# Gated linear attention layer followed by a top-2 mixture of experts

A Trainium2 kernel in raw Bass, and a series of changes to it. Each change is traced through the code, then its result is given.

The kernel runs gated linear attention over 16 tiles of 128 tokens, then routes each token to two of E = 8 experts. The gpsimd engine scatters token rows into the DRAM tensor `rows`, where expert e owns `CAP` = 2176 rows that are first filled from `pad_row`. The sync engine gathers blocks of 128 rows into the 13 buffers of `xg` for 39 slots; the first `EARLY` = 13 slots are blocks already full after ten tiles, and the rest wait for all tiles. The tensor, scalar and vector engines run each slot's two expert layers, and gpsimd scatters the weighted results to `results`, from which the final normalized output is made. Every engine has its own instruction stream in one block, and counted semaphores order all exchanges between them.

## The inputs

The reference program's inputs, by name, type and shape:

~~~text
L0_attn_x: float32 [1, 2048, 128]
L0_attn_Wq: float32 [128, 128]
L0_attn_Wk: float32 [128, 128]
L0_attn_Wv: float32 [128, 256]
L0_attn_Wg: float32 [128, 256]
L0_attn_Wgk1: float32 [128, 16]
L0_attn_Wgk2: float32 [16, 128]
L0_attn_bgk2: float32 [128]
L0_attn_Wo: float32 [256, 128]
L0_attn_g_norm_weight: float32 [64]
L0_ffn_Wr: float32 [128, 8]
L0_ffn_br: float32 [8]
L0_ffn_W1: float32 [8, 128, 512]
L0_ffn_b1: float32 [8, 512]
L0_ffn_W2: float32 [8, 512, 128]
L0_ffn_b2: float32 [8, 128]
~~~

## The kernel

This version passes the check below. Parts that the changes do not touch are left out, as marked.

~~~python
from contextlib import ExitStack
import concourse.bass as bass
from concourse import mybir
F32 = mybir.dt.float32
BF16 = mybir.dt.bfloat16
I32 = mybir.dt.int32
U32 = mybir.dt.uint32
ACT = mybir.ActivationFunctionType
ALU = mybir.AluOpType
AX_X = mybir.AxisListType.X
P = 128
HEADS = 4
EPS = 1e-5
GATE_NORMALIZER = 16.0
GROUP = 512
SAFE = 64.0
TOP = 2
FT = 2
AHEAD = 10
IDLE_PRODUCTS = 3
HELD = 13
W1S = 3
LOWER = 3
EARLY_TILES = 10
def build(nc, x, Wq, Wk, Wv, Wg, Wgk1, Wgk2, bgk2, Wo, g_norm, Wr, br, W1, b1, W2, b2, out):
    _, N, D = x.shape
    R = Wgk1.shape[1]
    DV = Wv.shape[1]
    E = Wr.shape[1]
    H = W1.shape[2]
    dk = P // HEADS
    dv = DV // HEADS
    T = N // P
    NG = N // GROUP
    TG = GROUP // P
    MID = P // 2 - 1
    HC = H // P
    DVC = DV // P
    NB = T // 2
    CAP = N + P
    ROW = D + 2
    SLOTS = (TOP * N - E) // P + E
    EARLY = (TOP * P * EARLY_TILES - E * (P - 1) + P - 1) // P
    EARLY_BATCHES = EARLY_TILES // 2
# ... lines 45 to 47 left out
    rows = nc.dram_tensor("expert_rows", [E * CAP, ROW], F32, kind="Internal").ap()
    results = nc.dram_tensor("expert_results", [TOP * N, D], F32, kind="Internal").ap()
    results_tok = results.rearrange("(p j k) d -> p j (k d)", p=P, k=TOP)
    with ExitStack() as ctx:
        def sb(name, shape, dt=F32):
            return ctx.enter_context(nc.sbuf_tensor(name, shape, dt))
        def sem(name):
            return ctx.enter_context(nc.semaphore(name))
# ... lines 56 to 67 left out
        b1_in = sb("b1_in", [E * HC, P])
        b1_sb = sb("b1_sb", [P, E * HC])
        w2_sb = sb("w2_sb", [P, E, HC * D])
        b2_sb = sb("b2_sb", [P, E, D])
        ident = sb("ident", [P, P])
        causal = sb("causal", [P, P])
        keep = sb("keep", [P, P], I32)
        before = sb("before", [P, P])
        before_count = sb("before_count", [P, P], BF16)
        ones_count = sb("ones_count", [P, P], BF16)
        head_pick = sb("head_pick", [P, HEADS])
        block_ones = sb("block_ones", [P, P])
        seg = sb("seg", [P, GROUP])
        eps_sb = sb("eps_sb", [P, 1])
        expert_id = sb("expert_id", [P, E])
        expert_row = sb("expert_row", [P, E])
        slot_id = sb("slot_id", [P, SLOTS])
        pad_row = sb("pad_row", [P, ROW])
        xT = sb("xT", [P, N])
        wgk1T = sb("wgk1T", [R, P])
        wgk = sb("wgk", [P, P])
        wo_sb = sb("wo_sb", [P, DVC, D + E])
        centre = sb("centre", [P, P])
        wrc = sb("wrc", [P, E])
        early = sb("cum_and_q", [P, 2, N])
        cum, qT = early[:, 0, :], early[:, 1, :]
        w1_sb = early[:, :, :].rearrange("p a n -> p (a n)")
        assert E * H == 2 * N
        kT = sb("kT", [P, N])
        gT = sb("gT", [P, N])
        dist = sb("dist", [P, 2, GROUP])
        eq = sb("eq", [P, 2, GROUP])
        ek = sb("ek", [P, 2, GROUP])
        rest = sb("rest", [P, T])
        hop = sb("hop", [P, T])
        carry = sb("carry", [P, T])
        qm = sb("qm", [P, N])
# ... lines 105 to 121 left out
        rstd = sb("rstd", [P, 2, 1])
        xr = sb("xr", [P, T, TOP, ROW])
        score = sb("score", [P, T, E])
        top8 = sb("top8", [P, T, 8])
# ... lines 126 to 145 left out
        pair_slot = sb("pair_slot", [P, 1])
        in_slot = sb("in_slot", [P, SLOTS])
        table = sb("table", [1, 2, SLOTS], I32)
        xg = sb("xg", [P, HELD, ROW])
        w1_buf = [km[:, n * H:(n + 1) * H] for n in range(W1S)]
        xgT, yb = (kT[:, 3 * D * n:3 * D * (n + 1)].rearrange("p (u d) -> p u d", d=D) for n in range(2))
# ... lines 152 to 164 left out
        worst = sb("worst", [1, 1])
        wide_flag = sb("wide_flag", [1, 1], I32)
        decay, outer, states, q_states = qm, km, qc, qc
        v_col = xr[:, :, 0, 0:D].rearrange("p t (h k) -> p t h k", k=dk)
        v_heads = v_sb[:, :, :].rearrange("p t (h v) -> p t h v", v=dv)
        psum = ctx.enter_context(nc.psum_tensor("psum", [P, 8, 512], F32))
# ... lines 171 to 180 left out
        s_seed = sem("constants_zeroed")
        s_const = sem("constants_made")
        s_dinit = sem("vector_buffers_set")
        s_job = sem("projection_in_psum")
# ... lines 185 to 225 left out
        s_woT_bank = sem("output_weights_transposed")
        s_woT = sem("output_weights_transposed_copied")
        s_wrc = sem("centred_router_copied")
        s_wol = sem("output_to_logit_weights_done")
        s_score = sem("score_kept")
        s_top = sem("top8_found")
        s_topat = sem("top_indices_found")
        s_hot = sem("one_hot_done")
        s_sofar = sem("running_hits_done")
        s_egap = sem("exp_gap_done")
        s_log_sum = sem("log_weight_sum_done")
        s_w1st = sem("first_weight_done")
        s_weight = sem("weights_done")
        s_place0 = sem("places_taken")
        s_placed = sem("places_picked")
        s_slot = sem("slots_done")
        s_xcopy = sem("second_rows_copied")
        s_pad = sem("rows_padded")
        s_scat_early = sem("early_rows_scattered")
        s_scat_late = sem("late_rows_scattered")
        s_pair = sem("pair_constant")
        s_early_count = sem("early_counts_in_psum")
        s_early_pos = sem("early_positions_in_psum")
        s_early_entries = sem("early_entries_in_psum")
        s_early_step = sem("early_table_step")
        s_early_table = sem("early_table_done")
        s_late_pos = sem("late_positions_in_psum")
        s_late_entries = sem("late_entries_in_psum")
        s_late_step = sem("late_table_step")
        s_late_table = sem("late_table_done")
        s_xg = [sem(f"rows_gathered{u}") for u in range(HELD)]
        s_w1 = sem("w1_loaded")
        s_w1_slot = sem("w1_copied_for_slot")
        s_gt = sem("rows_transposed")
        s_gT = sem("rows_transposed_copied")
        s_ha = sem("hidden_lower_in_psum")
        s_hb = sem("hidden_upper_in_psum")
# ... lines 263 to 288 left out
        def emptied(i):
            engine = jobs[i][2]
            return (s_jact if engine == "act" else s_jdve), sum(j[2] == engine for j in jobs[:i + 1])
        def bank_of(kind, g):
            return bank[at[kind, g] % 8]
        n_act = sum(j[2] == "act" for j in jobs)
        n_dve = len(jobs) - n_act
        def tiles(ap):
            return ap.rearrange("p (n c) -> p n c", c=P)
        def wide(ap, n):
            return ap.unsqueeze(2).to_broadcast([ap.shape[0], ap.shape[1], n])
        V_STEPS = 5 + 2 * NG
        V_END = 1 + dv * V_STEPS
        AGE_O, AGE_GATE, AGE_OUT, AGE_ROW, AGE_PLACE = 1, 2, 3, 4, 4
        ROUNDS = T + AGE_PLACE
        def factor_round(g):
            return (TG - 1) * (g - 1)
        def scaled(t):
            return 1 + max(0, t - TG + 1)
        groups_begun = {factor_round(g): g for g in range(1, NG)}
        groups_ended = {factor_round(g) + 1: g for g in range(1, NG)}
        def at_age(i, age):
            return i - age if 0 <= i - age < T else None
        def batch_at(i, lag):
            t = i - lag
            return t // 2 if 0 <= t < T and t % 2 else None
        EARLY_ROUND = T
        FIRST_ROWS = ROUNDS - 2
        assert EARLY_ROUND >= 2 * EARLY_BATCHES + AGE_PLACE
        def out_bank(i):
            return bank[4 + 2 * (i % 2)]
        def hot_of(b):
            return pile[:, b, 1:1 + 2 * TOP, :].rearrange("p (t k) e -> p t k e", k=TOP)
        def expert_of(engine, i):
            return engine.value_load(table[0:1, 0, i:i + 1], min_val=0, max_val=E - 1)
        block = ctx.enter_context(nc.Block())
        @block.sync
        def _(sp):
            for g in range(NG):
                sp.dma_start(x_sb[:, g * TG:(g + 1) * TG, 0:D], x_tok[:, g * TG:(g + 1) * TG, :]).then_inc(s_x[g], 16)
            sp.dma_start(wv_sb[:, :], Wv).then_inc(s_vgw, 16)
            sp.dma_start(wg_sb[:, :], Wg).then_inc(s_vgw, 16)
            sp.dma_start(wo_in[:, :, :], Wo.rearrange("(c p) d -> p c d", p=P)).then_inc(s_wo, 16)
            for c in range(P // dv):
                sp.dma_start(gnorm_sb[c * dv:(c + 1) * dv, :], g_norm.rearrange("(p a) -> p a", a=1)).then_inc(s_wo, 16)
            sp.wait_ge(s_const, 4)
            for e in range(E):
                sp.dma_start(rows[e * CAP:(e + 1) * CAP, :].rearrange("(n p) c -> p n c", p=P),
                             pad_row[:, :].unsqueeze(1).to_broadcast([P, CAP // P, ROW])).then_inc(s_pad, 16)
            sp.dma_start(w2_sb[:, :, :].rearrange("p e (j d) -> p e j d", d=D),
                         W2.rearrange("e (j p) d -> p e j d", p=P)).then_inc(s_w2, 16)
            sp.dma_start(b2_sb[:, :, :], b2.partition_broadcast(P)).then_inc(s_w2, 16)
            sp.wait_ge(s_qm, NG)
            for x in range(E):
                sp.dma_start(w1_sb[:, x * H:(x + 1) * H], W1[x, :, :]).then_inc(s_w1, 16)
            def gather(i):
                u = i % HELD
                if i == 0:
                    sp.wait_ge(s_early_table, 2)
                elif i == EARLY:
                    sp.wait_ge(s_late_table, 2)
                r = sp.value_load(table[0:1, 1, i:i + 1], min_val=0, max_val=E * CAP - P)
                if i == 0:
                    sp.wait_ge(s_scat_early, 16 * TOP * EARLY_TILES)
                elif i == EARLY:
                    sp.wait_ge(s_scat_late, 16 * TOP * (T - EARLY_TILES))
                if i >= HELD:
                    sp.wait_ge(s_out[(i - HELD) % AHEAD], ((i - HELD) // AHEAD + 1) * 16)
                sp.dma_start(xg[:, u, :], rows[bass.ds(r, P), :]).then_inc(s_xg[u], 16)
            for i in range(SLOTS):
                gather(i)
            for u in range(AHEAD):
                sp.wait_ge(s_out[u], 16 * len(range(u, SLOTS, AHEAD)))
            for g in range(T // FT):
                sp.dma_start(ysum[:, g * FT:(g + 1) * FT, :], results_tok[:, g * FT:(g + 1) * FT, :]).then_inc(s_ysum[g], 16)
            for g in range(T // FT):
                sp.wait_ge(s_result_even, g + 1)
                sp.wait_ge(s_result_odd, g + 1)
                sp.dma_start(out_rows[:, g * FT:(g + 1) * FT, :], result[:, g * FT:(g + 1) * FT, :]).then_inc(s_stored, 16)
            sp.wait_ge(s_stored, 16 * (T // FT))
        @block.gpsimd
        def _(pool):
            pool.memset(ident[:, :], 0.0).then_inc(s_seed, 1)
            pool.memset(causal[:, :], 1.0).then_inc(s_seed, 1)
            pool.memset(before[:, :], 1.0).then_inc(s_seed, 1)
            pool.memset(head_pick[:, :], 0.0).then_inc(s_seed, 1)
            pool.memset(block_ones[:, :], 0.0).then_inc(s_seed, 1)
            pool.memset(pad_row[:, :], 0.0).then_inc(s_seed, 1)
            n = [0]
            def const(ins):
                n[0] += 1
                ins.then_inc(s_const, 1)
                pool.wait_ge(s_const, n[0])
            pool.wait_ge(s_seed, 6)
            const(pool.affine_select(out=ident[:, :], in_=ident[:, :], compare_op=ALU.not_equal, fill=1.0,
# ... lines 384 to 388 left out
            def count_up(ap, pattern, base, channel):
                const(pool.iota(ap, pattern=pattern, base=base, channel_multiplier=channel,
                                allow_small_or_imprecise_dtypes=True))
            count_up(pad_row[:, ROW - 1:ROW].bitcast(U32), [[1, 1]], TOP * N, 1)
            for h in range(HEADS):
                const(pool.memset(head_pick[h * dk:(h + 1) * dk, h:h + 1], 1.0))
            for c in range(P // dv):
                const(pool.memset(block_ones[c * dv:(c + 1) * dv, c * dv:(c + 1) * dv], 1.0))
            count_up(expert_id[:, :], [[1, E]], 0, 0)
            count_up(expert_row[:, :], [[CAP, E]], 0, 0)
            count_up(pair_id[:, :], [[1, 1]], 0, 1)
            count_up(slot_id[:, :], [[1, SLOTS]], 0, 0)
            count_up(xr[:, :, :, ROW - 1].bitcast(U32), [[TOP * P, T], [1, TOP]], 0, TOP)
            pool.wait_ge(s_job, at["xT", NG - 1] + 1)
            pool.tensor_scalar(x_sb[:, :, 0:D], x_sb[:, :, 0:D], 0.5, None, ALU.mult).then_inc(s_xhalf, 1)
            def scale_first_k():
                pool.wait_ge(s_eq, 2)
                pool.tensor_tensor(km[:, 0:GROUP], kT[:, 0:GROUP], ek[:, 0, :], ALU.mult).then_inc(s_km, 1)
            def scale_k(t):
                g, u = t // TG, t % TG
                c = slice(t * P, (t + 1) * P)
                if u == 0:
                    pool.wait_ge(s_eq, 2 * (g + 1))
                pool.tensor_tensor(km[:, c], kT[:, c], ek[:, g % 2, u * P:(u + 1) * P], ALU.mult).then_inc(s_km, 1)
            scale_first_k()
            def gate_over_rms(t):
                pool.wait_ge(s_rr, t + 1)
                if t >= 2:
                    pool.wait_ge(s_og, t - 1)
                pool.tensor_tensor(rgate[:, t % 2, :, :], rrms[:, t % 2, :, :], gate[:, :, t * P:(t + 1) * P],
                                   ALU.mult).then_inc(s_rg, 1)
            def scatter_rows(t):
                for k in range(TOP):
                    pool.indirect_dma_start(out=rows[:, :], in_=xr[:, t, k, :], in_offset=None,
                                            out_offset=bass.IndirectOffsetOnAxis(ap=slot[:, t, k:k + 1], axis=0)
                                            ).then_inc(s_scat_early if t < EARLY_TILES else s_scat_late, 16)
            pool.wait_ge(s_jact, n_act)
            for i in range(ROUNDS + 2):
                t = at_age(i, AGE_GATE)
                if t is not None:
                    gate_over_rms(t)
                if TG <= i + 2 < T:
                    scale_k(i + 2)
                b = batch_at(i, AGE_PLACE + 1)
                if b is not None:
                    pool.wait_ge(s_slot, b + 1)
                    pool.wait_ge(s_weight, b + 1)
                    pool.wait_ge(s_xcopy, 2 * (b + 1))
                    if b == 0:
                        pool.wait_ge(s_pad, 16 * E)
                    scatter_rows(2 * b)
                b = batch_at(i, AGE_PLACE + 2)
                if b is not None:
                    scatter_rows(2 * b + 1)
            def scatter_results(i):
                u, r = i % AHEAD, i % HELD
                pool.wait_ge(s_xg[r], (i // HELD + 1) * 16)
                if i >= AHEAD:
                    pool.wait_ge(s_out[u], (i // AHEAD) * 16)
                pool.wait_ge(s_yw, i + 1)
                pool.indirect_dma_start(out=results[:, :], in_=yw[:, u, :], in_offset=None,
                                        bounds_check=TOP * N - 1, oob_is_err=False,
                                        out_offset=bass.IndirectOffsetOnAxis(ap=xg[:, r, ROW - 1:ROW].bitcast(U32), axis=0)
                                        ).then_inc(s_out[u], 16)
            for i in range(SLOTS):
                scatter_results(i)
            for g in range(T // FT):
                t = slice(g * FT, (g + 1) * FT)
                pool.wait_ge(s_ysum[g], 16)
                pool.tensor_tensor(acc[:, t, :], ysum[:, t, 0:D], ysum[:, t, D:2 * D], ALU.add).then_inc(s_acc, 1)
        @block.scalar
        def _(act):
# ... lines 461 to 477 left out
            def take_qk(g):
                c = slice(g * GROUP, (g + 1) * GROUP)
                act.wait_ge(s_job, at["q", g] + 1)
                act.activation(qT[:, c], bank_of("q", g)[:, :], ACT.Copy, scale=float(dk) ** -0.5).then_inc(s_jact, 1)
                act.wait_ge(s_job, at["k", g] + 1)
                act.activation(kT[:, c], bank_of("k", g)[:, :], ACT.Copy).then_inc(s_jact, 1)
# ... lines 484 to 504 left out
            act.wait_ge(s_flag, 1)
            too_wide = act.value_load(wide_flag[0:1, 0:1], min_val=0, max_val=1)
            with act.If(too_wide):
                act.wait_ge(s_qm, 1)
# ... lines 509 to 519 left out
            def copy_kmT(t):
                act.activation(kmT[:, t % 2, :], bank[6][:, 0:P], ACT.Copy).then_inc(s_kmT, 1)
            def carry_q(t):
                if t == 1:
                    act.wait_ge(s_carry, 1)
                act.wait_ge(s_qm, t // TG + 1)
                act.activation(qc[:, t * P:(t + 1) * P], qm[:, t * P:(t + 1) * P], ACT.Copy, scale=carry[:, t:t + 1]).then_inc(s_qc, 1)
            def copy_wrc():
                act.activation(wrc[:, :], bank[6][:, P:P + E], ACT.Copy).then_inc(s_wrc, 1)
            def copy_row(t):
                act.wait_ge(s_x1, t + 1)
                act.activation(xr[:, t, 1, 0:D], xr[:, t, 0, 0:D], ACT.Copy).then_inc(s_xcopy, 1)
# ... lines 532 to 539 left out
            def square_o(t):
                act.wait_ge(s_o, t + 1)
                act.activation(sq[:, t % 2, :, :], bank[4 + t % 2][:, 0:DV].rearrange("p (c t) -> p c t", t=P),
                               ACT.Square).then_inc(s_sq, 1)
# ... lines 544 to 552 left out
            def copy_rows(i):
                h = i % 3
                act.wait_ge(s_gt, i + 1)
                if i >= 3:
                    act.wait_ge(s_hb, i - 2)
                act.activation(xgT[:, h, :], bank[5][:, 0:P], ACT.Copy, scale=2.0).then_inc(s_gT, 1)
            def hidden_lower(i):
                h = i % 3
                if i == 0:
                    act.wait_ge(s_early_table, 2)
                elif i == EARLY:
                    act.wait_ge(s_late_table, 2)
                e = expert_of(act, i)
# ... lines 566 to 568 left out
                for n in range(LOWER):
                    act.activation(hT[:, h, n, :], bank[2 * (i % 2)][:, n * P:(n + 1) * P], ACT.Relu,
                                   bias=b1_sb[:, bass.ds(e * HC + n, 1)]).then_inc(s_hTa, 1)
            def act_step(i):
                hidden_lower(i)
                if i + 2 < SLOTS:
                    copy_rows(i + 2)
            for i in range(ROUNDS):
# ... lines 577 to 596 left out
            def normalize_odd(g):
                n = g * FT + 1
                act.wait_ge(s_fshift, g + 1)
                act.activation(result[:, n, :], acc[:, n, :], ACT.Identity, bias=fshift[:, g:g + 1],
                               scale=frstd[:, n:n + 1]).then_inc(s_result_odd, 1)
# ... lines 602 to 611 left out
        def _(dve):
# ... lines 613 to 620 left out
            dve.memset(seg[:, 0::P], 0.0).then_inc(s_dinit, 1)
            dve.wait_ge(s_const, 3)
            dve.tensor_copy(before_count[:, :], before[:, :]).then_inc(s_dinit, 1)
            dve.tensor_copy(keep[:, :], causal[:, :]).then_inc(s_dinit, 1)
            def take_xT(g):
                dve.wait_ge(s_job, at["xT", g] + 1)
                dve.tensor_copy(xT[:, g * GROUP:(g + 1) * GROUP], bank_of("xT", g)).then_inc(s_jdve, 1)
            def take_z(g):
                dve.wait_ge(s_job, at["z", g] + 1)
                if g == 0:
                    dve.wait_ge(s_gatew, 48)
                dve.tensor_scalar(zb[:, g * GROUP:(g + 1) * GROUP], bank_of("z", g), bgk2_sb[:, 0:1], None,
                                  ALU.add).then_inc(s_jdve, 1)
            take_xT(0)
            dve.wait_ge(s_job, at["wgk1T", 0] + 1)
# ... lines 636 to 643 left out
            def take_v(g):
                dve.wait_ge(s_job, at["v", g] + 1)
                dve.tensor_copy(v_sb[:, 2 * g:2 * g + 2, :], bank_of("v", g).rearrange("p (t v) -> p t v", v=DV)).then_inc(s_jdve, 1)
            def log_decays(g):
# ... lines 648 to 654 left out
                if g == 0:
                    dve.wait_ge(s_dinit, 10)
                dve.tensor_tensor_scan(cum[:, c], seg[:, :], gT[:, c], 0.0, ALU.mult, ALU.add).then_inc(s_cum, 1)
                dve.wait_ge(s_cum, g + 1)
                dve.tensor_tensor(rest[:, t], cg[:, :, P - 1], cg[:, :, MID], ALU.subtract).then_inc(s_rest, 1)
# ... lines 660 to 669 left out
            def scale_q(g):
                c = slice(g * GROUP, (g + 1) * GROUP)
                dve.wait_ge(s_eq, 2 * g + 1)
                if g == 0:
                    dve.wait_ge(s_jact, emptied(at["k", NG - 1])[1])
                dve.tensor_tensor(qm[:, c], qT[:, c], eq[:, g % 2, :], ALU.mult).then_inc(s_qm, 1)
# ... lines 676 to 681 left out
            dve.wait_ge(s_rest, NG)
            dve.tensor_tensor(hop[:, 1:T], rest[:, 0:T - 1], tiles(cum[:, :])[:, 1:T, MID], ALU.add).then_inc(s_hop, 1)
            scale_q(0)
            dve.wait_ge(s_span, 2 * NG)
# ... lines 686 to 693 left out
            dve.tensor_scalar(wo_sb[:, :, 0:D], wo_in[:, :, :], gnorm_sb[:, 0:1], 0.5, ALU.mult, ALU.mult).then_inc(s_wo2, 1)
            dve.tensor_scalar(centre[:, :], ident[:, :], -1.0 / D, None, ALU.add).then_inc(s_centre, 1)
            pair_step = [0]
            def pair_const(ins):
                pair_step[0] += 1
                ins.then_inc(s_pair, 1)
                dve.wait_ge(s_pair, pair_step[0])
            dve.wait_ge(s_const, 15)
            pair_const(dve.tensor_reduce(pair_pick[:, :], ident[:, :].rearrange("p (n e) -> p e n", e=E), AX_X, ALU.add))
            pair_const(dve.tensor_tensor(pair_pick_id[:, :], pair_pick[:, :], expert_id[:, :], ALU.mult))
            pair_const(dve.tensor_reduce(pair_value[:, 0:1], pair_pick_id[:, :], AX_X, ALU.add))
            pair_const(dve.tensor_tensor(pair_n[:, :], pair_id[:, :], pair_value[:, 0:1], ALU.subtract))
            pair_const(dve.tensor_scalar(pair_first[:, :], pair_n[:, :], float(P // E), None, ALU.mult))
            pair_const(dve.tensor_scalar(pair_next[:, :], pair_first[:, :], float(P), None, ALU.add))
            pair_const(dve.tensor_scalar(pair_value[:, 1:2], pair_value[:, 0:1], float(CAP), float(P - CAP), ALU.mult, ALU.add))
            pair_const(dve.tensor_tensor(pair_value[:, 1:2], pair_value[:, 1:2], pair_first[:, :], ALU.add))
            dve.wait_ge(s_flag, 1)
            too_wide = dve.value_load(wide_flag[0:1, 0:1], min_val=0, max_val=1)
            with dve.If(too_wide):
                with dve.Fori(0, dv) as v:
                    turn = v * V_STEPS + 1
                    dve.wait_ge(s_turn, turn)
                    dve.tensor_scalar(v_col, v_heads[:, :, :, bass.ds(v, 1)].to_broadcast([P, T, HEADS, dk]),
                                      1.0, None, ALU.mult).then_inc(s_turn, 1)
                    for g in range(NG):
# ... lines 719 to 721 left out
                    dve.wait_ge(s_turn, turn + 2 + NG)
                    dve.tensor_tensor_scan(states[:, :], decay[:, :], outer[:, :], 0.0, ALU.mult, ALU.add).then_inc(s_turn, 1)
                    for g in range(NG):
                        c = slice(g * GROUP, (g + 1) * GROUP)
                        dve.wait_ge(s_turn, turn + 3 + NG + g)
                        dve.tensor_tensor(q_states[:, c], qT[:, c], states[:, c], ALU.mult).then_inc(s_turn, 1)
                    dve.wait_ge(s_turn, turn + 4 + 2 * NG)
                    dve.tensor_scalar(v_heads[:, :, :, bass.ds(v, 1)].rearrange("p t h a -> p t (h a)"),
                                      bank[4][:, 0:T * HEADS].rearrange("p (t h) -> p t h", h=HEADS),
                                      1.0, None, ALU.mult).then_inc(s_turn, 1)
# ... lines 732 to 740 left out
            def mask_scores(t):
                dve.wait_ge(s_a, t + 1)
                if t >= 2:
                    dve.wait_ge(s_o, t - 1)
                dve.copy_predicated(aT[:, t % 2, :, :], keep[:, :].unsqueeze(1).to_broadcast([P, HEADS, P]),
                                    psum[:, 0:HEADS, 0:P]).then_inc(s_aT, 1)
            def residual(t):
                if t == 0:
                    dve.wait_ge(s_xhalf, 1)
                dve.tensor_tensor(res[:, t % 2, :], bank[7][:, 256:256 + D + E], x_sb[:, t, :], ALU.add).then_inc(s_res, 1)
            def update_state(t):
                if t >= 2:
# ... lines 753 to 755 left out
                else:
                    dve.wait_ge(s_state, t)
                    dve.scalar_tensor_tensor(state[:, t % 2, :], state[:, (t - 1) % 2, :], carry[:, t:t + 1],
                                             bank[7][:, 0:DV], ALU.mult, ALU.add).then_inc(s_state, 1)
            def take_score(t):
                b = t % 2
                dve.wait_ge(s_rstd, t + 1)
                dve.scalar_tensor_tensor(score[:, t, :], res[:, b, D:D + E], rstd[:, b, :], br_sb[:, :], ALU.mult,
                                         ALU.add).then_inc(s_score, 1)
            def take_stats(t):
                dve.wait_ge(s_res, t + 1)
                dve.bn_stats(stats[:, t % 2, :], res[:, t % 2, 0:D]).then_inc(s_st, 1)
            def mean_var(t):
                dve.wait_ge(s_st, t + 1)
                if t >= 2:
                    dve.wait_ge(s_x1, t - 1)
                dve.bn_aggr(mv[:, t % 2, :], stats[:, t % 2, :]).then_inc(s_mv, 1)
            def gate_o(t):
                dve.wait_ge(s_rg, t + 1)
                dve.tensor_tensor(ogT[:, t % 2, :, :], bank[4 + t % 2][:, 0:DV].rearrange("p (c t) -> p c t", t=P),
                                  rgate[:, t % 2, :, :], ALU.mult).then_inc(s_og, 1)
            def normalize(t):
                b = t % 2
                dve.wait_ge(s_rstd, t + 1)
                dve.tensor_scalar(xr[:, t, 0, 0:D], res[:, b, 0:D], mv[:, b, 0:1], rstd[:, b, :],
                                  ALU.subtract, ALU.mult).then_inc(s_x1, 1)
            def copy_woT():
                dve.wait_ge(s_woT_bank, 1)
                dve.tensor_copy(res[:, :, 0:D], bank[7][:, 256:256 + DVC * D].rearrange("p (c d) -> p c d", d=P)).then_inc(s_woT, 1)
            def take_logit_weights():
                dve.tensor_scalar(wo_sb[:, :, D:D + E], bank[7][:, 256:256 + DVC * E].rearrange("p (c e) -> p c e", e=E), 2.0, None,
                                  ALU.mult).then_inc(s_wol, 1)
            def find_max(b):
                dve.wait_ge(s_score, 2 * b + 2)
                for t in (2 * b, 2 * b + 1):
                    dve.max(top8[:, t, :], score[:, t, :]).then_inc(s_top, 1)
            def find_index(b):
                dve.wait_ge(s_top, 2 * b + 2)
                for t in (2 * b, 2 * b + 1):
                    dve.max_index(top_at[:, t, :], top8[:, t, :], score[:, t, :]).then_inc(s_topat, 1)
            def one_hot(b):
                tt = slice(2 * b, 2 * b + 2)
                dve.wait_ge(s_topat, 2 * b + 2)
                dve.tensor_tensor(hot_of(b), expert_id[:, :].unsqueeze(1).unsqueeze(1).to_broadcast([P, 2, TOP, E]),
                                  top_at[:, tt, 0:TOP].unsqueeze(3).to_broadcast([P, 2, TOP, E]), ALU.is_equal).then_inc(s_hot, 1)
            def count_hits(b):
                dve.wait_ge(s_hot, b + 1)
                if b:
                    dve.wait_ge(s_sofar, b)
                with nc.allow_low_precision(reason="counts up to the number of tiles are exact"):
                    dve.tensor_reduce(pile[:, b + 1, 0, :], pile[:, b, :, :].rearrange("p r e -> p e r"), AX_X, ALU.add).then_inc(s_sofar, 1)
            def weigh(b):
                tt = slice(2 * b, 2 * b + 2)
                dve.wait_ge(s_w1st, b + 1)
                dve.tensor_tensor(xr[:, tt, 1, D], egap[:, tt], xr[:, tt, 0, D], ALU.mult).then_inc(s_weight, 1)
            def take_places(b):
                tt = slice(2 * b, 2 * b + 2)
                dve.tensor_tensor(place[:, tt, :], bank[7][:, 400:400 + 2 * E].rearrange("p (t e) -> p t e", e=E),
                                  expert_row[:, :].unsqueeze(1).to_broadcast([P, 2, E]), ALU.add).then_inc(s_place0, 1)
            def pick_places(b):
                tt = slice(2 * b, 2 * b + 2)
                dve.wait_ge(s_place0, b + 1)
                dve.tensor_tensor(placed[:, tt, :, :], hot_of(b), place[:, tt, :].unsqueeze(2).to_broadcast([P, 2, TOP, E]),
                                  ALU.mult).then_inc(s_placed, 1)
            def sum_places(b):
                tt = slice(2 * b, 2 * b + 2)
                dve.wait_ge(s_placed, b + 1)
                with nc.allow_low_precision(reason="one whole number and zeros"):
                    dve.tensor_reduce(slot[:, tt, :], placed[:, tt, :, :], AX_X, ALU.add).then_inc(s_slot, 1)
            early_step, late_step = [0], [0]
            def early_chain(ins):
                early_step[0] += 1
                ins.then_inc(s_early_step, 1)
                dve.wait_ge(s_early_step, early_step[0])
            def late_chain(ins):
                late_step[0] += 1
                ins.then_inc(s_late_step, 1)
                dve.wait_ge(s_late_step, late_step[0])
            def early_pairs():
                dve.wait_ge(s_early_count, 1)
                early_chain(dve.tensor_tensor(pair_counts[:, :], bank[3][:, 0:E], pair_pick[:, :], ALU.mult))
                early_chain(dve.tensor_reduce(pair_count[:, :], pair_counts[:, :], AX_X, ALU.add))
                early_chain(dve.tensor_tensor(pair_full[:, :], pair_count[:, :], pair_next[:, :], ALU.is_ge))
            def early_slots():
                dve.wait_ge(s_early_pos, 1)
                early_chain(dve.tensor_copy(pair_slot[:, :], bank[3][:, E:E + 1]))
                early_chain(dve.tensor_scalar(in_slot[:, 0:EARLY], slot_id[:, 0:EARLY], pair_slot[:, 0:1], pair_full[:, 0:1],
                                              ALU.is_equal, ALU.mult))
                early_chain(dve.tensor_scalar(pair_taken[:, :], pair_slot[:, :], float(EARLY), pair_full[:, 0:1], ALU.is_lt, ALU.mult))
            def early_table():
                dve.wait_ge(s_early_entries, 1)
                for k, base in enumerate((0, CAP - P)):
                    dve.tensor_scalar(table[:, k, 0:EARLY], bank[3][0:1, 64 * (k + 1):64 * (k + 1) + EARLY], float(base), None,
                                      ALU.add).then_inc(s_early_table, 1)
            def late_pairs():
                late_chain(dve.tensor_tensor(pair_counts[:, :], bank[7][:, 432:432 + E], pair_pick[:, :], ALU.mult))
                late_chain(dve.tensor_reduce(pair_count[:, :], pair_counts[:, :], AX_X, ALU.add))
                late_chain(dve.tensor_tensor(pair_used[:, :], pair_count[:, :], pair_first[:, :], ALU.is_gt))
                late_chain(dve.tensor_tensor(pair_late[:, :], pair_used[:, :], pair_taken[:, :], ALU.subtract))
            def late_slots():
                dve.wait_ge(s_late_pos, 1)
                late_chain(dve.tensor_copy(pair_slot[:, :], bank[7][:, 440:441]))
                late_chain(dve.tensor_scalar(in_slot[:, EARLY:SLOTS], slot_id[:, 0:SLOTS - EARLY], pair_slot[:, 0:1], pair_late[:, 0:1],
                                             ALU.is_equal, ALU.mult))
            def late_table():
                dve.wait_ge(s_late_entries, 1)
                for k, base in enumerate((0, CAP - P)):
                    dve.tensor_scalar(table[:, k, EARLY:SLOTS], bank[7][0:1, 64 * k:64 * k + SLOTS - EARLY], float(base), None,
                                      ALU.add).then_inc(s_late_table, 1)
            slot_expert = {}
            def copy_w1(i):
                if i == 0:
                    dve.wait_ge(s_early_table, 2)
                    dve.wait_ge(s_w1, 16 * E)
                elif i == EARLY:
                    dve.wait_ge(s_late_table, 2)
                e = slot_expert[i] = expert_of(dve, i)
                if i >= W1S:
                    dve.wait_ge(s_hb, i - W1S + 1)
                dve.tensor_copy(w1_buf[i % W1S], w1_sb[:, bass.ds(e * H, H)]).then_inc(s_w1_slot, 1)
            def hidden_upper(i):
                h = i % 3
                e = slot_expert[i]
                dve.wait_ge(s_hb, i + 1)
                if i >= 3:
                    dve.wait_ge(s_ye, i - 2)
                for n in range(LOWER, HC):
                    dve.tensor_scalar(hT[:, h, n, :], bank[2 * (i % 2) + 1][:, (n - LOWER) * P:(n - LOWER + 1) * P],
                                      b1_sb[:, bass.ds(e * HC + n, 1)], 0.0, ALU.add, ALU.max).then_inc(s_hTb, 1)
            def weighted(i):
                h, u = i % 3, i % AHEAD
                e = slot_expert.pop(i)
                dve.wait_ge(s_ye, i + 1)
                dve.tensor_tensor(yb[:, h, :], out_bank(i)[:, 0:D], b2_sb[:, bass.ds(e, 1), :].rearrange("p a d -> p (a d)"),
                                  ALU.add).then_inc(s_yb, 1)
                dve.wait_ge(s_yb, i + 1)
                if i >= AHEAD:
                    dve.wait_ge(s_out[u], (i // AHEAD) * 16)
                r = i % HELD
                dve.scalar_tensor_tensor(yw[:, u, :], yb[:, h, :], xg[:, r, D:D + 1], xg[:, r, 0:D],
                                         ALU.mult, ALU.add).then_inc(s_yw, 1)
            def dve_step(i):
                if i + W1S < SLOTS:
                    copy_w1(i + W1S)
                if i + 1 < SLOTS:
                    hidden_upper(i + 1)
                weighted(i)
            dve.wait_ge(s_jact, n_act)
            dve.memset(bank[7][:, 0:DV], 0.0).then_inc(s_blank, 1)
            dve.wait_ge(s_router, 32)
            dve.wait_ge(s_const, 15)
            for i in range(ROUNDS + 1):
                scored = batch_at(i, AGE_OUT)
                placing = batch_at(i, AGE_PLACE)
                was_placed = batch_at(i, AGE_PLACE + 1)
                def take(stage, age):
                    t = at_age(i, age)
                    if t is not None:
                        stage(t)
                def take_batch(stage, b):
                    if b is not None:
                        stage(b)
# ... lines 918 to 939 left out
                take(normalize, AGE_OUT)
                take_batch(find_max, scored)
                take_batch(find_index, scored)
                take_batch(one_hot, scored)
                if i == 0:
                    copy_woT()
                if i == 1:
                    take_logit_weights()
                if i in groups_begun:
                    distances(groups_begun[i])
                if i in groups_ended:
                    scale_q(groups_ended[i])
                if i == EARLY_ROUND:
                    early_slots()
            copy_w1(2)
            dve.wait_ge(s_w2, 32)
            hidden_upper(0)
            dve_step(0)
            late_pairs()
            dve_step(1)
            late_slots()
            dve_step(2)
            late_table()
            for i in range(3, SLOTS):
                dve_step(i)
            def normalize_even(g):
                n = g * FT
                dve.wait_ge(s_frs, g + 1)
                dve.scalar_tensor_tensor(fshift[:, g:g + 1], fmv[:, n + 1, 0:1], -1.0, frstd[:, n + 1:n + 2], ALU.mult,
                                         ALU.mult).then_inc(s_fshift, 1)
                dve.tensor_scalar(result[:, n, :], acc[:, n, :], fmv[:, n, 0:1], frstd[:, n:n + 1],
                                  ALU.subtract, ALU.mult).then_inc(s_result_even, 1)
            for g in range(T // FT):
                t = slice(g * FT, (g + 1) * FT)
                dve.wait_ge(s_acc, g + 1)
                for n in range(g * FT, (g + 1) * FT):
                    dve.bn_stats(fstats[:, n, :], acc[:, n, :]).then_inc(s_fst, 1)
# ... lines 977 to 983 left out
        def _(pe):
            mm = nc.tensor.matmul
            def job(kind, g):
# ... lines 987 to 991 left out
                if kind == "xT":
                    pe.wait_ge(s_x[g], 16)
                    if g == 0:
                        pe.wait_ge(s_const, 1)
                    for u in range(TG):
                        last = nc.tensor.transpose(b[:, u * P:(u + 1) * P], x_sb[:, g * TG + u, 0:D], ident[:, :])
# ... lines 998 to 1027 left out
            for i, (kind, g, _) in enumerate(jobs):
                if i == len(jobs) - 2:
                    pe.wait_ge(s_flag, 1)
                    too_wide = pe.value_load(wide_flag[0:1, 0:1], min_val=0, max_val=1)
                job(kind, g)
            spare = len(jobs) % 8
# ... lines 1034 to 1084 left out
            def transpose_km(t):
                return nc.tensor.transpose(bank[6][:, 0:P], km[:, t * P:(t + 1) * P], ident[:, :])
            def sum_squares(t):
                pe.wait_ge(s_sq, t + 1)
                return mm(bank[6][:, 256:512], block_ones[:, :], sq[:, t % 2, :, :].rearrange("p c t -> p (c t)"),
                          start=True, stop=True)
            def centre_router():
                pe.wait_ge(s_centre, 1)
                return mm(bank[6][:, P:P + E], centre[:, :], wr_sb[:, :], start=True, stop=True)
            def transpose_wo():
                pe.wait_ge(s_blank, 1)
                for c in range(DVC):
                    last = nc.tensor.transpose(bank[7][:, 256 + c * P:256 + (c + 1) * P], wo_sb[:, c, 0:D], ident[:, :])
                last.then_inc(s_woT_bank, 1)
            def logit_weights():
                for c in range(DVC):
                    last = mm(bank[7][:, 256 + c * E:256 + (c + 1) * E], res[:, c, 0:D], wrc[:, :], start=True, stop=True)
                return last
# ... lines 1103 to 1209 left out
            def pe_step(i):
                if i + 1 < SLOTS:
                    hidden(i + 1)
                if i + 2 < SLOTS:
                    transpose_rows(i + 2)
                expert_out(i)
            def early_counts():
                pe.wait_ge(s_aT, T)
                pe.wait_ge(s_sofar, EARLY_BATCHES)
                mm(bank[3][:, 0:E], ones_count[:, :], pile[:, EARLY_BATCHES, 0, :], start=True, stop=True).then_inc(s_early_count, 1)
            def early_positions():
                pe.wait_ge(s_early_step, 3)
                mm(bank[3][:, E:E + 1], before[:, :], pair_full[:, :], start=True, stop=True).then_inc(s_early_pos, 1)
# ... lines 1223 to 1228 left out
            def late_positions():
                pe.wait_ge(s_late_step, 4)
                mm(bank[7][:, 440:441], before[:, :], pair_late[:, :], start=True, stop=True).then_inc(s_late_pos, 1)
# ... lines 1232 to 1265 left out
_INS = ['L0_attn_x', 'L0_attn_Wq', 'L0_attn_Wk', 'L0_attn_Wv', 'L0_attn_Wg', 'L0_attn_Wgk1', 'L0_attn_Wgk2', 'L0_attn_bgk2', 'L0_attn_Wo', 'L0_attn_g_norm_weight', 'L0_ffn_Wr', 'L0_ffn_br', 'L0_ffn_W1', 'L0_ffn_b1', 'L0_ffn_W2', 'L0_ffn_b2']
_OUTS = [((1, 2048, 128), 'float32')]
def kernel(**inputs):
# ... lines 1269 to 1274 left out
    for name in _INS:
        a = _np.ascontiguousarray(inputs[name])
        arrays[f"in_{name}_dram"] = a
        args.append(nc.dram_tensor(f"in_{name}_dram", a.shape, _mybir.dt.from_np(a.dtype), kind="ExternalInput").ap())
    for i, (shape, dtype) in enumerate(_OUTS):
        dt = _mybir.dt.from_np(_np.dtype(dtype))
        args.append(nc.dram_tensor(f"out_{i}_dram", shape, dt, kind="ExternalOutput").ap())
# ... lines 1282 to 1286 left out
~~~

## The check

Each version is built for the chip and then run in the instruction-level simulator with its race detector on. The run must end, and the outputs must be finite and agree with the reference within bounds. A version can fail by a data race (a PSUM bank conflict among them), a semaphore race, a deadlock, NaN or inf, wrong values, a read of memory that it has not written, or a refusal by the build. The simulator fills memory that was never written with NaN and refuses most reads of bytes that still belong to an earlier tile.

## Change 1, to the kernel above

This one passes the check and is taken as given; some later changes start from it.

~~~diff
--- before.py
+++ after.py
@@ -83,6 +83,7 @@
         expert_row = sb("expert_row", [P, E])
         slot_id = sb("slot_id", [P, SLOTS])
         pad_row = sb("pad_row", [P, ROW])
+        region_end = sb("region_end", [1, E], I32)
         xT = sb("xT", [P, N])
         wgk1T = sb("wgk1T", [R, P])
         wgk = sb("wgk", [P, P])
@@ -241,6 +242,7 @@
         s_slot = sem("slots_done")
         s_xcopy = sem("second_rows_copied")
         s_pad = sem("rows_padded")
+        s_ends = sem("region_ends_known")
         s_scat_early = sem("early_rows_scattered")
         s_scat_late = sem("late_rows_scattered")
         s_pair = sem("pair_constant")
@@ -332,15 +334,18 @@
             for c in range(P // dv):
                 sp.dma_start(gnorm_sb[c * dv:(c + 1) * dv, :], g_norm.rearrange("(p a) -> p a", a=1)).then_inc(s_wo, 16)
             sp.wait_ge(s_const, 4)
-            for e in range(E):
-                sp.dma_start(rows[e * CAP:(e + 1) * CAP, :].rearrange("(n p) c -> p n c", p=P),
-                             pad_row[:, :].unsqueeze(1).to_broadcast([P, CAP // P, ROW])).then_inc(s_pad, 16)
+            sp.dma_start(rows[CAP - P:CAP, :], pad_row[:, :]).then_inc(s_pad, 16)
             sp.dma_start(w2_sb[:, :, :].rearrange("p e (j d) -> p e j d", d=D),
                          W2.rearrange("e (j p) d -> p e j d", p=P)).then_inc(s_w2, 16)
             sp.dma_start(b2_sb[:, :, :], b2.partition_broadcast(P)).then_inc(s_w2, 16)
             sp.wait_ge(s_qm, NG)
             for x in range(E):
                 sp.dma_start(w1_sb[:, x * H:(x + 1) * H], W1[x, :, :]).then_inc(s_w1, 16)
+            def pad_ends():
+                sp.wait_ge(s_ends, 1)
+                for e in range(E):
+                    r = sp.value_load(region_end[0:1, e:e + 1], min_val=0, max_val=E * CAP - P)
+                    sp.dma_start(rows[bass.ds(r, P), :], pad_row[:, :]).then_inc(s_pad, 16)
             def gather(i):
                 u = i % HELD
                 if i == 0:
@@ -355,7 +360,10 @@
                 if i >= HELD:
                     sp.wait_ge(s_out[(i - HELD) % AHEAD], ((i - HELD) // AHEAD + 1) * 16)
                 sp.dma_start(xg[:, u, :], rows[bass.ds(r, P), :]).then_inc(s_xg[u], 16)
-            for i in range(SLOTS):
+            for i in range(EARLY):
+                gather(i)
+            pad_ends()
+            for i in range(EARLY, SLOTS):
                 gather(i)
             for u in range(AHEAD):
                 sp.wait_ge(s_out[u], 16 * len(range(u, SLOTS, AHEAD)))
@@ -434,8 +442,6 @@
                     pool.wait_ge(s_slot, b + 1)
                     pool.wait_ge(s_weight, b + 1)
                     pool.wait_ge(s_xcopy, 2 * (b + 1))
-                    if b == 0:
-                        pool.wait_ge(s_pad, 16 * E)
                     scatter_rows(2 * b)
                 b = batch_at(i, AGE_PLACE + 2)
                 if b is not None:
@@ -847,6 +853,8 @@
                 for k, base in enumerate((0, CAP - P)):
                     dve.tensor_scalar(table[:, k, 0:EARLY], bank[3][0:1, 64 * (k + 1):64 * (k + 1) + EARLY], float(base), None,
                                       ALU.add).then_inc(s_early_table, 1)
+            def region_ends():
+                dve.tensor_tensor(region_end[:, :], bank[7][0:1, 432:432 + E], expert_row[0:1, :], ALU.add).then_inc(s_ends, 1)
             def late_pairs():
                 late_chain(dve.tensor_tensor(pair_counts[:, :], bank[7][:, 432:432 + E], pair_pick[:, :], ALU.mult))
                 late_chain(dve.tensor_reduce(pair_count[:, :], pair_counts[:, :], AX_X, ALU.add))
@@ -955,6 +963,7 @@
             dve.wait_ge(s_w2, 32)
             hidden_upper(0)
             dve_step(0)
+            region_ends()
             late_pairs()
             dve_step(1)
             late_slots()
~~~

## Change 2, on top of change 1

~~~diff
--- before.py
+++ after.py
@@ -342,6 +342,7 @@
             for x in range(E):
                 sp.dma_start(w1_sb[:, x * H:(x + 1) * H], W1[x, :, :]).then_inc(s_w1, 16)
             def pad_ends():
+                sp.wait_ge(s_const, 4)
                 sp.wait_ge(s_ends, 1)
                 for e in range(E):
                     r = sp.value_load(region_end[0:1, e:e + 1], min_val=0, max_val=E * CAP - P)
@@ -356,6 +357,7 @@
                 if i == 0:
                     sp.wait_ge(s_scat_early, 16 * TOP * EARLY_TILES)
                 elif i == EARLY:
+                    sp.wait_ge(s_pad, 16 * (E + 1))
                     sp.wait_ge(s_scat_late, 16 * TOP * (T - EARLY_TILES))
                 if i >= HELD:
                     sp.wait_ge(s_out[(i - HELD) % AHEAD], ((i - HELD) // AHEAD + 1) * 16)
~~~

The sync engine now waits for `s_const` at 4 at the start of `pad_ends`, and for `s_pad` at `16 * (E + 1)` before the gather of slot `EARLY`. Two things are to be checked: whether the transfers that increment `s_pad` add up to exactly the awaited value, and whether `region_ends` can be reached on the vector engine without any gather that follows the `s_pad` wait.

Nine transfers raise `s_pad` by 16: `sp.dma_start(rows[CAP - P:CAP, :], pad_row[:, :])` once, and one per pass of `for e in range(E)` in `pad_ends`. With E = 8 that is 144, and `16 * (E + 1)` is 144. All nine are issued before `gather(13)`, `EARLY` being 13. The Trainium skill's page "DMA: Bandwidth & Descriptors" says that the full increment means the data has landed, so 144 means that all nine have. The 13 earlier gathers take no padded row: ten tiles give 2560 rows, eight experts strand at most 8 × 127, and so at least 13 full blocks exist for `pair_full` to select.

`region_ends()` follows `dve_step(0)`. In that stretch the vector engine waits for `s_hb` at 2 and `s_ye` at 1. `pe_step(0)` runs `hidden(1)`, `transpose_rows(2)` and `expert_out(0)`, so it needs slots 0 to 2, which `for i in range(EARLY)` gathers before `pad_ends`. The new wait for `s_const` at 4 repeats one that the sync stream has already passed. Both waits are met.

Verdict: it passes the check.

Result: the version passed the check.

## Change 3, on top of change 1

~~~diff
--- before.py
+++ after.py
@@ -356,6 +356,7 @@
                 if i == 0:
                     sp.wait_ge(s_scat_early, 16 * TOP * EARLY_TILES)
                 elif i == EARLY:
+                    sp.wait_ge(s_pad, 16 * E)
                     sp.wait_ge(s_scat_late, 16 * TOP * (T - EARLY_TILES))
                 if i >= HELD:
                     sp.wait_ge(s_out[(i - HELD) % AHEAD], ((i - HELD) // AHEAD + 1) * 16)
~~~

The sync engine's `gather` gains a wait for `s_pad` to reach `16 * E` before it loads the rows of slot `EARLY`. Two things are to be checked: whether `s_pad` at that value means that every transfer into `rows` from `pad_row` has landed, and whether `region_ends` can run without any gather that follows the wait.

The version it starts from raises `s_pad` in nine transfers: one to `rows[CAP - P:CAP, :]` early in the sync stream, and E = 8 in `pad_ends`, issued back to back. The total is 9 × 16 = 144, and the added wait asks for 128. The first block gives 16, so seven of the eight transfers in `pad_ends` are enough to pass it. Experts 0 to 6 can supply the count, and so can experts 1 to 7.

No wait stands between those eight. The Trainium skill's page "DMA: Bandwidth & Descriptors" warns that transfers in flight on one semaphore mix their engines' increments, so an intermediate value does not tell which bytes have landed. At 128, one expert's end rows may still be unwritten when `gather(13)` reads `rows`. The wait is ambiguous, which is a semaphore race, and a chip could gather stale rows.

`region_ends()` follows `dve_step(0)`, which with `pe_step(0)` needs slots 0 to 2. Those come from `for i in range(EARLY)`, ahead of the wait, so nothing blocks there. The fault is the count of 128.

Verdict: it fails with a semaphore race.

Result: the version failed with a semaphore race.

~~~text
SemaphoreRace: SP (I-383) waits for semaphore $174 rows_padded >= 128, which can be met by SP (I-272) (incremented it to 32), SP (I-286) (incremented it to 48), SP (I-300) (incremented it to 64), SP (I-314) (incremented it to 80), SP (I-328) (incremented it to 96), SP (I-342) (incremented it to 112), SP (I-356) (incremented it to 128) and also by SP (I-286) (incremented it to 48), SP (I-300) (incremented it to 64), SP (I-314) (incremented it to 80), SP (I-328) (incremented it to 96), SP (I-342) (incremented it to 112), SP (I-356) (incremented it to 128), SP (I-370) (incremented it to 144): on hardware the wait may pass after either.
~~~

## Change 4, to the kernel above

~~~diff
--- before.py
+++ after.py
@@ -351,6 +351,7 @@
                 if i == 0:
                     sp.wait_ge(s_scat_early, 16 * TOP * EARLY_TILES)
                 elif i == EARLY:
+                    sp.wait_ge(s_pad, 16 * E)
                     sp.wait_ge(s_scat_late, 16 * TOP * (T - EARLY_TILES))
                 if i >= HELD:
                     sp.wait_ge(s_out[(i - HELD) % AHEAD], ((i - HELD) // AHEAD + 1) * 16)
~~~

The sync engine's `gather` gains a wait for `s_pad` to reach `16 * E` before it loads the rows of slot `EARLY`. Two things are to be checked: whether the pad transfers issued earlier on the sync engine bring `s_pad` to that value, and whether none of those transfers depends on an instruction that comes after this wait.

The loop `for e in range(E)` at the start of the sync stream issues E = 8 transfers from `pad_row`, each with `.then_inc(s_pad, 16)`. They add up to 128, and the new wait asks for `16 * E` = 128, so the value means that all eight have delivered their full increment. The Trainium skill's page "DMA: Bandwidth & Descriptors" makes that full increment the sign that the data has landed.

What holds the eight transfers back is `sp.wait_ge(s_const, 4)`. `s_const` is raised by the gpsimd `const` calls, which stand ahead of that engine's waits for `s_job`, and `gather(13)`, where the new wait sits, comes long after the pad loop on the sync stream. No transfer of the eight lies behind the wait.

The wait is in fact met before it is reached. gpsimd passes `pool.wait_ge(s_pad, 16 * E)` at its first batch, before any `scatter_rows`, and `gather(0)` waits for `s_scat_early` at 16 × 2 × 10 = 320, which only those scatters raise. By slot 13 `s_pad` already stands at 128, and the sync engine goes on to its `s_scat_late` wait.

Verdict: it passes the check.

Result: the version passed the check.
